# A change to a kernel

A Trainium2 kernel in raw Bass. Each change is traced through the code before it is run; then its result is given, and at the end why.

## The inputs

From the reference program:

~~~python
kernel_name = 'mk_xattn_ffn_d1_seqx_r8_9e84fe'
~~~

The reference program's inputs, by name, type and shape:

~~~text
x: float32 [4, 256, 256]
ctx_1024: float32 [4, 256, 128]
L0_xattn_Wq: float32 [256, 2048]
L0_xattn_Wk: float32 [128, 2048]
L0_xattn_Wv: float32 [128, 2048]
L0_xattn_Wo: float32 [2048, 256]
L0_xattn_gq: float32 [128]
L0_xattn_gk: float32 [128]
L0_ffn_W_fc: float32 [1024, 256]
L0_ffn_W_proj: float32 [256, 1024]
~~~

## The kernel

This version passes the check below. Parts that the changes do not touch are left out, as marked.

~~~python
import concourse.bass as bass
from concourse import mybir
from contextlib import ExitStack
def xattn_ffn(nc, x, ctx, Wq, Wk, Wv, Wo, gq, gk, W_fc, W_proj, out):
    f32 = mybir.dt.float32
    f32r = mybir.dt.float32r
    bf16 = mybir.dt.bfloat16
    ALU = mybir.AluOpType
    ACT = mybir.ActivationFunctionType
    AX = mybir.AxisListType
    P = 128
    B, SQ, DIM = x.shape
    SKV, CD = ctx.shape[1:]
    D = gq.shape[0]
    H = Wq.shape[1] // D
    HID = W_fc.shape[0]
    GROUP = 64
    NT = B * SQ // P
    KC = DIM // P
    HT = HID // P
    HALF = B * SQ // 2
    QT = SQ // P
    KT = SKV // P
    T4 = HALF // P
    PAIRS = H // 2
    STEPS = B * PAIRS
    UT = 2 * KT
    NG = 2 * KC * HID // GROUP
    SG = NG // STEPS
    EPS = 1e-5
    EPS_F = 2.0 ** -23
    CLIP = 1.00117176771164e-08
# ... lines 33 to 35 left out
    flat3 = "p a b -> p (a b)"
    es = ExitStack()
    with es:
        def sb(name, shape, dt=f32):
            return es.enter_context(nc.sbuf_tensor(name, shape, dt))
        def sem(name):
            return es.enter_context(nc.semaphore(name))
# ... lines 43 to 54 left out
        ones = sb("ones", [P, 1])
# ... lines 56 to 67 left out
        WvT = sb("WvT", [P, H, CD])
# ... lines 69 to 85 left out
        ksq = sb("ksq", [P, UT, D])
# ... lines 87 to 89 left out
        kn = sb("kn", [P, UT, D])
# ... lines 91 to 94 left out
        ql = sb("ql", [P, 2, SQ], f32r)
        qv = sb("qv", [P, UT])
        fq = sb("fq", [P, UT])
        mx = [sb(f"mx{u}", [P, QT]) for u in range(2)]
        nb = [sb(f"nb{u}", [P, QT]) for u in range(2)]
        su = [sb(f"su{u}", [P, QT]) for u in range(2)]
        rs = [sb(f"rs{u}", [P, QT]) for u in range(2)]
        Pr = [sb(f"Pr{u}", [P, QT, SKV]) for u in range(2)]
        PTh = [sb(f"PTh{u}", [P, KT, SQ], f32r) for u in range(2)]
        PTl = [sb(f"PTl{u}", [P, KT, SQ], f32r) for u in range(2)]
        Oh = [sb(f"Oh{u}", [P, SQ], f32r) for u in range(2)]
        Ol = [sb(f"Ol{u}", [P, SQ], f32r) for u in range(2)]
        hr = [Pr[0][:, :, :].rearrange(flat3), Pr[1][:, :, :].rearrange(flat3)]
        hs = [kn[:, :, :].rearrange(flat3), ksq[:, :, :].rearrange(flat3)]
        h4 = [qsq[:, :, :].rearrange(flat3), Wor[:, H // 2:H // 2 + 2, :].rearrange(flat3)]
        ha = ct[:, :, :].rearrange(flat3).rearrange("p (g t) -> p g t", g=2)
        fv = sb("fv", [P, NT])
        fr = sb("fr", [P, NT])
        yo = xn
        def bank(name):
            return es.enter_context(nc.psum_tensor(name, [P, 512], f32))
        bA = bank("bA")
        bB = bank("bB")
        bS = [bank("bS0"), bank("bS1")]
        bT = [bank("bT0"), bank("bT1")]
        bO = bank("bO")
        bY = bank("bY")
# ... lines 122 to 140 left out
        ksq_done = sem("ksq_done"); qsq_done = sem("qsq_done"); qh_done = sem("qh_done")
        pth_done = [sem("pth_done0"), sem("pth_done1")]
        kh_done = sem("kh_done"); oh_done = sem("oh_done")
        exp_done = [sem("exp_done0"), sem("exp_done1")]
        red_done = sem("red_done"); kv_done = sem("kv_done"); kn_done = sem("kn_done"); ql_done = sem("ql_done")
        ptl_done = [sem("ptl_done0"), sem("ptl_done1")]
        kl_done = sem("kl_done"); ol_done = sem("ol_done"); qv_done = sem("qv_done")
        mx_done = [sem("mx_done0"), sem("mx_done1")]
        nb_done = [sem("nb_done0"), sem("nb_done1")]
        rec_done = [sem("rec_done0"), sem("rec_done1")]
        pn_done = [sem("pn_done0"), sem("pn_done1")]
        rk_done = sem("rk_done"); fq_done = sem("fq_done"); x1_done = sem("x1_done")
        f1_done = sem("f1_done"); hr_done = sem("hr_done"); hs_done = sem("hs_done")
        sh_done = sem("sh_done"); sl_done = sem("sl_done"); h4_done = sem("h4_done"); ha_done = sem("ha_done")
        f2_done = sem("f2_done"); fs_done = sem("fs_done"); fv_done = sem("fv_done"); fr_done = sem("fr_done")
        yo_done = sem("yo_done")
        WWsteps = H // 2
        TURNS_C = NT * CD // 512
        turn_banks = [bS[0], bS[1], bT[0], bY, bS[0], bS[1]]
        wv_banks = [bS[0], bS[1], bT[0], bO]
        ww_banks = [bT[0], bO, bT[1], bY]
        wt_banks = [bS[0], bS[1], bT[0], bT[1]]
        x2_banks = [bO, bY, bT[0], bT[1]]
        sTh = WWh[:, :, :].rearrange(flat3).rearrange("p (j t) -> p j t", j=HT)
        sTl = WWl[:, :, :].rearrange(flat3).rearrange("p (j t) -> p j t", j=HT)
        h_banks = [bA, bB, bS[0]]
        f_banks = [[bS[1], bO], [bY, bT[0]]]
        fs_bank = bT[1]
        def known(n):
            return isinstance(n, int)
        block = es.enter_context(nc.Block())
        @block.sync
        def _(sp):
            def load_k(n, pair):
                if not known(n) or n >= 1:
                    sp.wait_ge(wk_done, n)
                sp.dma_start(Wkr[:, :, :].rearrange(flat3), Wk[:, bass.ds(2 * D * pair, 2 * D)]).then_inc(s_wk, 16)
            def load_q(n, pair):
                if not known(n) or n >= 1:
                    sp.wait_ge(wq_done, n)
                sp.dma_start(Wqr[:, :, :, :].rearrange("p c u d -> p c (u d)"),
                             Wq.rearrange("(c p) n -> p c n", p=P)[:, :, bass.ds(2 * D * pair, 2 * D)]).then_inc(s_wq, 16)
            sp.dma_start(xt[:, 0:QT, :], x_v[:, 0:QT, :]).then_inc(s_x[0], 16)
            sp.dma_start(ct[:, :, :], ctx_v).then_inc(s_c, 16)
            load_k(0, 0)
            load_q(0, 0)
            sp.dma_start(xt[:, QT:NT, :], x_v[:, QT:NT, :]).then_inc(s_x[1], 16)
            sp.dma_start(Wvr[:, :, :], Wv.rearrange("p (h d) -> p h d", d=D)).then_inc(s_wv, 16)
            for m in range(2):
                hs_ = slice(m * H // 2, (m + 1) * H // 2)
                sp.dma_start(Wor[:, hs_, :], Wo.rearrange("(h p) n -> p h n", p=P)[:, hs_, :]).then_inc(s_wo[m], 16)
                if m == 0:
                    load_k(1, 1)
                    load_q(1, 1)
            sp.dma_start(fpr[:, 0:NG // 2, :].rearrange(flat3).rearrange("p (j d) -> p j d", j=HT),
                         W_fc.rearrange("(j p) d -> p j d", p=P)).then_inc(s_ffn, 16)
            sp.dma_start(fpr[:, NG // 2:NG, :].rearrange(flat3).rearrange("p (t h) -> p t h", t=KC),
                         W_proj.rearrange("(t p) h -> p t h", p=P)).then_inc(s_ffn, 16)
            for b in range(B):
                f = b * PAIRS
                with sp.Fori(f + (0 if b else 2), f + PAIRS) as n:
                    load_k(n, n - f)
                    load_q(n, n - f)
            for n in range(4):
                sp.wait_ge(yo_done, n + 1)
                sp.dma_start(out_v[:, 2 * n:2 * n + 2, :], yo[:, 2 * n:2 * n + 2, :]).then_inc(s_out, 16)
            sp.wait_ge(s_out, 64)
        @block.gpsimd
        def _(gp):
            gp.memset(mhalf[:, :], -0.5).then_inc(s_mh, 1)
            gp.memset(ones[:, :], 1.0).then_inc(s_const, 1)
            gp.memset(ident[:, :], 0.0).then_inc(s_const0, 1)
            gp.memset(identb[:, :], 0.0).then_inc(s_const0, 1)
# ... lines 214 to 217 left out
            gp.wait_ge(s_mh, 1)
            def split(n, src, loaded, hi, lo, used, hi_done, done):
                if not known(n) or n >= 1:
                    gp.wait_ge(used, n)
                gp.wait_ge(loaded, 16 * (n + 1))
                gp.sem_inc(s_own, 1)
                gp.tensor_scalar(hi, src, 1.0, 1.0, ALU.mult, ALU.mult).then_inc(hi_done, 1)
                gp.wait_ge(hi_done, n + 1)
                gp.sem_inc(s_own, 1)
                gp.tensor_tensor(lo, src, hi.bitcast(f32), ALU.subtract).then_inc(done, 1)
            def split_q(n):
                flat = "p c u d -> p (c u d)"
                split(n, Wqr[:, :, :, :].rearrange(flat), s_wq, Wqh[:, :, :, :].rearrange(flat),
                      Wql[:, :, :, :].rearrange(flat), q_done, wqh_done, wq_done)
            def split_k(n):
                split(n, Wkr[:, :, :].rearrange(flat3), s_wk, Wkh[:, :, :].rearrange(flat3),
                      Wkl[:, :, :].rearrange(flat3), k_done, wkh_done, wk_done)
            def rsqrt_k(n):
                gp.wait_ge(kv_done, n + 1)
                gp.tensor_tensor(rk[:, :], kv[:, :], mhalf[:, 0:UT], ALU.pow).then_inc(rk_done, 1)
            def rsqrt_q(n):
                gp.wait_ge(qv_done, n + 1)
                gp.tensor_tensor(fq[:, :], qv[:, :], mhalf[:, 0:UT], ALU.pow).then_inc(fq_done, 1)
            def rsqrt_ln(call, b, rows=1):
                s = slice(b * QT, (b + rows) * QT)
                gp.wait_ge(s_lnv, call)
                gp.tensor_tensor(rstd[:, s], lnv[:, s], mhalf[:, 0:QT * rows], ALU.pow).then_inc(s_rstd, 1)
            def norm_p(n):
                gp.wait_ge(rec_done[0], n + 1)
                gp.sem_inc(s_own, 1)
                for t in range(QT):
                    last = gp.tensor_scalar(Pr[0][:, t, :], Pr[0][:, t, :], rs[0][:, t:t + 1], 1.0,
                                            ALU.mult, ALU.mult)
                last.then_inc(pn_done[0], 1)
            def ternary(i):
                gp.wait_ge(t_pn, i + 1)
                gp.tensor_tensor(wpos[:, :, :], wpos[:, :, :], wneg[:, :, :], ALU.subtract).then_inc(t_dif, 1)
                gp.wait_ge(t_dif, i + 1)
                gp.sem_inc(s_own, 1)
                gp.tensor_tensor(wt[:, bass.ds(SG * i, SG), :], wpos[:, :, :],
                                 gsr[:, :].unsqueeze(2).broadcast_to([P, SG, GROUP]), ALU.mult).then_inc(t_done, 1)
            rsqrt_ln(1, 0)
            split_k(0)
# ... lines 261 to 268 left out
            split_k(2)
            def body(i, ln=None):
                if not known(i) or i + 3 < STEPS:
                    split_k(i + 3)
                if not known(i) or i + 1 < STEPS:
                    rsqrt_q(i + 1)
                if not known(i) or i + 2 < STEPS:
                    split_q(i + 2)
                    rsqrt_k(i + 2)
                if not known(i) or i + 1 < STEPS:
                    norm_p(i + 1)
                ternary(i)
                if ln is not None:
                    rsqrt_ln(ln + 3, ln)
            for b in range(B):
                f = b * PAIRS
                body(f, ln=b - 1 if b else None)
                with gp.Fori(f + 1, f + PAIRS if b < B - 1 else STEPS - 3) as i:
                    body(i)
            for i in range(STEPS - 3, STEPS):
                body(i)
            rsqrt_ln(B + 2, B - 1)
            for g in range(2):
                for j in range(HT):
                    m = g * HT + j
                    gp.wait_ge(h4_done, m + 1)
                    if j == 0:
                        gp.tensor_copy(ha[:, g, :], h4[m % 2]).then_inc(ha_done, 1)
                    else:
                        gp.wait_ge(ha_done, m)
                        gp.tensor_tensor(ha[:, g, :], ha[:, g, :], h4[m % 2], ALU.add).then_inc(ha_done, 1)
                gp.wait_ge(fv_done, g + 1)
                gp.tensor_tensor(fr[:, g * T4:(g + 1) * T4], fv[:, g * T4:(g + 1) * T4], mhalf[:, 0:T4],
                                 ALU.pow).then_inc(fr_done, 1)
        @block.scalar
        def _(act):
            act.dma_start(gqt[:, :], gq.rearrange("(p o) -> p o", o=1)).then_inc(s_g, 16)
            act.dma_start(gkt[:, :], gk.rearrange("(p o) -> p o", o=1)).then_inc(s_g, 16)
            def turned(n):
                act.wait_ge(s_turn, n + 1)
                if n < TURNS_C:
                    dst = cTh[:, 4 * n:4 * n + 4, :]
                else:
                    dst = xTh[:, n - TURNS_C, :, :]
                act.activation(dst.rearrange(flat3), turn_banks[n][:, :], ACT.Copy).then_inc(s_th, 1)
            def k_square(n):
                act.wait_ge(k_done, n + 1)
                act.activation(ksq[:, :, :].rearrange(flat3), bB[:, :], ACT.Square).then_inc(ksq_done, 1)
            def q_parts(n):
                act.wait_ge(q_done, n + 1)
                act.activation(qsq[:, :, :].rearrange(flat3), bA[:, :], ACT.Square).then_inc(qsq_done, 1)
                act.activation(qh[:, :, :].rearrange(flat3), bA[:, :], ACT.Copy).then_inc(qh_done, 1)
            def pt_hi(i, u):
                act.wait_ge(pt_done[u], i + 1)
                act.activation(PTh[u][:, :, :].rearrange(flat3), bT[u][:, :], ACT.Copy).then_inc(pth_done[u], 1)
            def k_hi(n):
                act.wait_ge(kt_done, n + 1)
                act.activation(kh[:, :, :].rearrange(flat3), bT[1][:, :], ACT.Copy, scale=gg[:, 0:1]).then_inc(kh_done, 1)
            def o_hi(i, u):
                act.wait_ge(av_done, 2 * i + u + 1)
                act.activation(Oh[u][:, :], bO[:, u * SQ:(u + 1) * SQ], ACT.Copy).then_inc(oh_done, 1)
            def exps(n, u):
                act.wait_ge(nb_done[u], n + 1)
                for t in range(QT):
                    last = act.activation(Pr[u][:, t, :], bS[u][:, t * SKV:(t + 1) * SKV], ACT.Exp,
                                          bias=nb[u][:, t:t + 1], scale=fq[:, QT * u + t:QT * u + t + 1],
                                          accum_out=su[u][:, t:t + 1])
                last.then_inc(exp_done[u], 1)
            def norm_p(i):
                act.wait_ge(rec_done[1], i + 1)
                for t in range(QT):
                    last = act.activation(Pr[1][:, t, :], Pr[1][:, t, :], ACT.Copy, scale=rs[1][:, t:t + 1])
                last.then_inc(pn_done[1], 1)
            def ternary(i):
                act.wait_ge(s_ffn, 32)
                act.activation(wb[:, bass.ds(SG * i, SG), :].rearrange(flat3),
                               fpr[:, bass.ds(SG * i, SG), :].rearrange(flat3), ACT.Copy, scale=2.0).then_inc(t_wb, 1)
                act.wait_ge(t_wb, i + 1)
                for k in range(SG):
                    last = act.activation(wabs[:, k, :], wb[:, bass.ds(SG * i + k, 1), :].rearrange(flat3), ACT.Abs,
                                          accum_out=gsum[:, bass.ds(SG * i + k, 1)])
                last.then_inc(t_sum, 1)
            def wv_copy(n):
                act.wait_ge(s_wvT, n + 1)
                act.activation(WvT[:, 4 * n:4 * n + 4, :].rearrange(flat3), wv_banks[n][:, :], ACT.Copy).then_inc(s_wvc, 1)
            def ww_hi(n):
                act.wait_ge(s_ww, n + 1)
                act.activation(WWh[:, 2 * n:2 * n + 2, :].rearrange(flat3), ww_banks[n % 4][:, :],
                               ACT.Copy).then_inc(s_wwh, 1)
            act.wait_ge(s_c, 16)
            act.activation(ch[:, :, :], ct[:, :, :], ACT.Copy).then_inc(s_ch, 1)
            for n in range(TURNS_C + 1):
                turned(n)
# ... lines 362 to 379 left out
            ww_hi(7)
            def body(i):
                ahead = not known(i) or i + 1 < STEPS
                if ahead:
                    q_parts(i + 1)
                    k_hi(i + 1)
                pt_hi(i, 0)
                if not known(i) or i + 2 < STEPS:
                    k_square(i + 2)
                norm_p(i)
                ternary(i)
                o_hi(i, 0)
                pt_hi(i, 1)
                if ahead:
                    exps(i + 1, 0)
                o_hi(i, 1)
                if ahead:
                    exps(i + 1, 1)
            with act.Fori(0, STEPS - 2) as i:
                body(i)
            body(STEPS - 2)
            body(STEPS - 1)
            def weights(n):
                act.wait_ge(s_wt, n + 1)
                act.activation((w1T[:, n, :] if n < 2 else w2T[:, 4 * (n - 2):4 * (n - 2) + 4, :].rearrange(flat3)),
                               wt_banks[n][:, :].bitcast(bf16), ACT.Copy).then_inc(s_wtc[0], 1)
            def turned_2(b):
                act.wait_ge(s_turn, TURNS_C + B + b + 1)
                act.activation(xTh[:, b, :, :].rearrange(flat3), x2_banks[b][:, :], ACT.Copy).then_inc(s_th, 1)
            weights(0)
            turned_2(0)
            turned_2(1)
            weights(2)
            for m in range(2 * HT):
                if m == 2:
                    turned_2(2)
                    turned_2(3)
                act.wait_ge(f1_done, m + 1)
                act.activation(hr[m % 2], h_banks[m % 3][:, :], ACT.Relu).then_inc(hr_done, 1)
                act.wait_ge(hr_done, m + 1)
                if m >= 2:
                    act.wait_ge(sl_done, m - 1)
                act.activation(hs[m % 2], hr[m % 2], ACT.Square).then_inc(hs_done, 1)
                act.wait_ge(hs_done, m + 1)
                if m >= 2:
                    act.wait_ge(ha_done, m - 1)
                act.activation(h4[m % 2], hs[m % 2], ACT.Square).then_inc(h4_done, 1)
        @block.tensor
        def _(pe):
            def three(dst, sth, stl, mvh, mvl, start, stop, **kw):
                pe.matmul(dst, sth, mvh, start=start, stop=False, **kw)
                pe.matmul(dst, sth, mvl, start=False, stop=False, **kw)
                return pe.matmul(dst, stl, mvh, start=False, stop=stop, **kw)
            def turn_x(dst, b):
                for c in range(KC):
                    for t in range(QT):
                        last = pe.transpose(dst[:, (QT * c + t) * P:(QT * c + t + 1) * P],
                                            xn[:, QT * b + t, c * P:(c + 1) * P], ident[:, :])
                last.then_inc(s_turn, 1)
            def keys(n, b):
                pe.wait_ge(wk_done, n + 1)
                if not known(n) or n >= 1:
                    pe.wait_ge(kn_done, n)
                for t in range(KT):
                    last = three(bB[:, t * 2 * D:(t + 1) * 2 * D], cTh[:, KT * b + t, :], cTl[:, KT * b + t, :],
                                 Wkh[:, :, :].rearrange(flat3), Wkl[:, :, :].rearrange(flat3), True, True)
                last.then_inc(k_done, 1)
            def queries(n, b):
                pe.wait_ge(wq_done, n + 1)
                if not known(n) or n >= 1:
                    pe.wait_ge(qv_done, n)
                for u in range(2):
                    for c in range(KC):
                        last = three(bA[:, u * SQ:(u + 1) * SQ], Wqh[:, c, u, :], Wql[:, c, u, :],
                                     xTh[:, b, c, :], xTl[:, b, c, :], c == 0, c == KC - 1)
                last.then_inc(q_done, 1)
            def turn_p(i, u):
                pe.wait_ge(pn_done[u], i + 1)
                if u == 1 and (not known(i) or i + 1 < STEPS):
                    pe.wait_ge(kl_done, i + 2)
                elif not known(i) or i >= 1:
                    pe.wait_ge(ptl_done[u], i)
                for t in range(QT):
                    for k in range(KT):
                        last = pe.transpose(bT[u][:, k * SQ + t * P:k * SQ + (t + 1) * P],
                                            Pr[u][:, t, k * P:(k + 1) * P], ident[:, :])
                last.then_inc(pt_done[u], 1)
            def turn_k(n):
                pe.wait_ge(kn_done, n + 1)
                if not known(n) or n >= 2:
                    pe.wait_ge(ptl_done[1], n - 1)
                for t in range(KT):
                    for u in range(2):
                        last = pe.transpose(bT[1][:, u * SKV + t * P:u * SKV + (t + 1) * P], kn[:, 2 * t + u, :], ident[:, :])
                last.then_inc(kt_done, 1)
            def project(i, u, pair, start=False):
                pe.wait_ge(ol_done, 2 * i + u + 1)
                for t in range(QT):
                    s = slice(t * P, (t + 1) * P)
                    last = three(bY[:, t * DIM:(t + 1) * DIM], Oh[u][:, s], Ol[u][:, s],
                                 WWh[:, bass.ds(2 * pair + u, 1), :].rearrange(flat3),
                                 WWl[:, bass.ds(2 * pair + u, 1), :].rearrange(flat3),
                                 start and t == 0, False, skip_group_check=True)
                last.then_inc(y_done, 1)
            def attend(i, u, b):
                pe.wait_ge(ptl_done[u], i + 1)
                for k in range(KT):
                    last = three(bO[:, u * SQ:(u + 1) * SQ], ch[:, KT * b + k, :], cl[:, KT * b + k, :],
                                 PTh[u][:, k, :], PTl[u][:, k, :], k == 0, k == KT - 1)
                last.then_inc(av_done, 1)
            def sums_q(n):
                pe.wait_ge(qsq_done, n + 1)
                pe.wait_ge(ql_done, n + 1)
                for j in range(UT):
                    u, t = divmod(j, QT)
                    last = pe.matmul(bA[:, j:j + 1], qsq[:, u, t * P:(t + 1) * P], ones[:, :], start=True, stop=True)
                last.then_inc(ssq_done, 1)
            def scores(n, u):
                pe.wait_ge(kl_done, n + 1)
                if not known(n) or n >= 1:
                    pe.wait_ge(exp_done[u], n)
                for t in range(QT):
                    s = slice(t * P, (t + 1) * P)
                    last = three(bS[u][:, t * SKV:(t + 1) * SKV], qh[:, u, s], ql[:, u, s], kh[:, u, :], kl[:, u, :],
                                 True, True)
                last.then_inc(s_done[u], 1)
# ... lines 506 to 514 left out
            keys(0, 0)
            pe.wait_ge(s_tl, TURNS_C + 1)
            queries(0, 0)
            pe.wait_ge(s_wv, 16)
# ... lines 519 to 522 left out
            def wv_wo(n):
# ... lines 524 to 529 left out
                if n == 3:
                    pe.wait_ge(s_tl, TURNS_C + 2)
                if n >= 4:
                    pe.wait_ge(s_wwl, n - 3)
# ... lines 534 to 546 left out
            wv_wo(3)
            pe.wait_ge(s_tl, TURNS_C + B)
            scores(0, 0)
            scores(0, 1)
            for n in range(4, WWsteps):
                wv_wo(n)
            def body(i, b, bn, bm, pair, before, start=False):
                ahead = not known(i) or i + 1 < STEPS
                if ahead:
                    queries(i + 1, bn)
                if known(i) and i == 0:
                    pe.wait_ge(s_wwl, WWsteps)
                    pe.wait_ge(s_cl, 1)
                if before is not None:
                    project(i - 1, 1, before)
                if ahead:
                    turn_k(i + 1)
                turn_p(i, 0)
                if not known(i) or i + 2 < STEPS:
                    keys(i + 2, bm)
                if ahead:
                    sums_q(i + 1)
                    scores(i + 1, 0)
                attend(i, 0, b)
                turn_p(i, 1)
                if ahead:
                    scores(i + 1, 1)
                if start and b:
                    pe.wait_ge(x1_done, b)
                project(i, 0, pair, start)
                attend(i, 1, b)
            for b in range(B):
                f = b * PAIRS
                body(f, b, b, b, 0, PAIRS - 1 if b else None, start=True)
                with pe.Fori(f + 1, f + PAIRS - 2) as i:
                    body(i, b, b, b, i - f, i - (f + 1))
                body(f + PAIRS - 2, b, b, b + 1, PAIRS - 2, PAIRS - 3)
                body(f + PAIRS - 1, b, b + 1, b + 1, PAIRS - 1, PAIRS - 2)
            pe.wait_ge(t_done, STEPS)
            for n in range(4):
                if n >= 2:
                    pe.wait_ge(ptl_done[n - 2], STEPS)
                dst = wt_banks[n][:, :].bitcast(bf16)
                for t in range(8):
                    if n < 2:
                        src = w1b[:, t, n * P:(n + 1) * P]
                    else:
                        j, c = 4 * (n - 2) + t // 2, t % 2
                        src = w2b[:, c, j * P:(j + 1) * P]
                    last = pe.transpose(dst[:, t * P:(t + 1) * P], src, identb[:, :])
                last.then_inc(s_wt, 1)
            project(STEPS - 1, 1, PAIRS - 1)
            def turn_x2(b):
                pe.wait_ge(s_xn, B + b + 1)
                if b == 0:
                    pe.wait_ge(ol_done, 2 * STEPS)
                if b == 1:
                    pe.wait_ge(x1_done, B)
                if b >= 2:
                    pe.wait_ge(s_wtc[b - 2], 2)
                turn_x(x2_banks[b], b)
            turn_x2(0)
            turn_x2(1)
            def up(m):
                g, j = divmod(m, HT)
                if m == 0:
                    pe.wait_ge(s_wtc[0], 1)
                    pe.wait_ge(s_wtc[1], 1)
                if j == 0:
                    pe.wait_ge(s_tl, TURNS_C + B + 2 * (g + 1))
                if m == 2:
                    pe.wait_ge(s_wtc[0], 1)
                if m >= 3:
                    pe.wait_ge(hr_done, m - 2)
                dst = h_banks[m % 3][:, :].rearrange("p (r t) -> p r t", r=2)
                for c in range(KC):
                    w = w1T[:, c, j * P:(j + 1) * P]
                    pe.matmul(dst, w, xTh[:, 2 * g:2 * g + 2, c, :], start=c == 0, stop=False)
                    last = pe.matmul(dst, w, xTl[:, 2 * g:2 * g + 2, c, :], start=False, stop=c == KC - 1)
                last.then_inc(f1_done, 1)
            def down(m):
                g, j = divmod(m, HT)
                pe.wait_ge(sl_done, m + 1)
                if m == 0:
                    for q in s_wtc:
                        pe.wait_ge(q, 2)
                    pe.wait_ge(s_tl, TURNS_C + B + 1)
                if m == HT:
                    pe.wait_ge(s_tl, TURNS_C + 2 * B)
                for t in range(T4):
                    dst = f_banks[g][t // 2][:, (t % 2) * DIM:(t % 2 + 1) * DIM]
                    s = slice(t * P, (t + 1) * P)
                    for part in (sTh, sTl):
                        last = pe.matmul(dst, part[:, j, s], w2T[:, j, :], start=j == 0 and t % 2 == 0 and part is sTh,
                                         stop=False, skip_group_check=True)
                last.then_inc(f2_done, 1)
            def sums_f(g):
                pe.wait_ge(ha_done, HT * (g + 1))
                for t in range(T4):
                    col = g * T4 + t
                    last = pe.matmul(fs_bank[:, col:col + 1], ha[:, g, t * P:(t + 1) * P], ones[:, :], start=True, stop=True)
                last.then_inc(fs_done, 1)
            up(0)
            up(1)
            turn_x2(2)
            turn_x2(3)
            for m in range(2 * HT):
                if m + 2 < 2 * HT:
                    up(m + 2)
                down(m)
                if m == HT + 1:
                    sums_f(0)
            sums_f(1)
        @block.vector
        def _(dve):
            def ln_stats(b, call, rows=1):
                ts = range(b * QT, (b + rows) * QT)
                for t in ts:
                    last = dve.bn_stats(stats[:, t, :], xt[:, t, :])
                last.then_inc(s_st, 1)
                dve.wait_ge(s_st, call)
                for t in ts:
                    last = dve.bn_aggr(mv[:, t, :], stats[:, t, :])
                last.then_inc(s_mv, 1)
                dve.wait_ge(s_mv, call)
                s = slice(b * QT, (b + rows) * QT)
                dve.tensor_scalar(lnv[:, s], mv[:, s, 1], EPS, None, ALU.add).then_inc(s_lnv, 1)
            def ln_norm(b, call, rows=1):
                dve.wait_ge(s_rstd, call)
                for t in range(b * QT, (b + rows) * QT):
                    last = dve.tensor_scalar(xn[:, t, :], xt[:, t, :], mv[:, t, 0:1], rstd[:, t:t + 1],
                                             ALU.subtract, ALU.mult)
                    if t % QT == QT - 1:
                        last.then_inc(s_xn, 1)
            def low(dst, src, hi):
                return dve.tensor_tensor(dst, src, hi.bitcast(f32), ALU.subtract)
            def turned(n):
                dve.wait_ge(s_th, n + 1)
                if n < TURNS_C:
                    s = slice(4 * n, 4 * n + 4)
                    low(cTl[:, s, :].rearrange(flat3), turn_banks[n][:, :], cTh[:, s, :].rearrange(flat3)).then_inc(s_tl, 1)
                else:
                    b = n - TURNS_C
                    low(xTl[:, b, :, :].rearrange(flat3), turn_banks[n][:, :],
                        xTh[:, b, :, :].rearrange(flat3)).then_inc(s_tl, 1)
            def var_k(n):
                dve.wait_ge(ksq_done, n + 1)
                dve.tensor_reduce(ssk[:, :], ksq[:, :, :], AX.X, ALU.add).then_inc(red_done, 1)
                dve.wait_ge(red_done, n + 1)
                dve.tensor_scalar(kv[:, :], ssk[:, :], 1.0 / D, EPS, ALU.mult, ALU.add).then_inc(kv_done, 1)
            def norm_k(n):
                dve.wait_ge(rk_done, n + 1)
                dve.tensor_tensor(kn[:, :, :], bB[:, :].rearrange("p (t d) -> p t d", t=UT),
                                  rk[:, :].unsqueeze(2).broadcast_to([P, UT, D]), ALU.mult).then_inc(kn_done, 1)
            def q_lo(n):
                dve.wait_ge(qh_done, n + 1)
                low(ql[:, :, :].rearrange(flat3), bA[:, :], qh[:, :, :].rearrange(flat3)).then_inc(ql_done, 1)
            def pt_lo(i, u):
                dve.wait_ge(pth_done[u], i + 1)
                low(PTl[u][:, :, :].rearrange(flat3), bT[u][:, :], PTh[u][:, :, :].rearrange(flat3)).then_inc(ptl_done[u], 1)
            def k_lo(n):
                dve.wait_ge(kh_done, n + 1)
                dve.scalar_tensor_tensor(kl[:, :, :].rearrange(flat3), bT[1][:, :], gg[:, 0:1],
                                         kh[:, :, :].rearrange(flat3).bitcast(f32),
                                         ALU.mult, ALU.subtract).then_inc(kl_done, 1)
            def o_lo(i, u):
                dve.wait_ge(oh_done, 2 * i + u + 1)
                low(Ol[u][:, :], bO[:, u * SQ:(u + 1) * SQ], Oh[u][:, :]).then_inc(ol_done, 1)
            def var_q(n):
                dve.wait_ge(ssq_done, n + 1)
                dve.tensor_scalar(qv[:, :], bA[:, 0:UT], EPS * D, None, ALU.add).then_inc(qv_done, 1)
            def maxes(n, u):
                dve.wait_ge(s_done[u], n + 1)
                dve.tensor_reduce(mx[u][:, :], bS[u][:, :].rearrange("p (t k) -> p t k", t=QT), AX.X,
                                  ALU.max).then_inc(mx_done[u], 1)
                dve.wait_ge(mx_done[u], n + 1)
                dve.wait_ge(fq_done, n + 1)
                dve.scalar_tensor_tensor(nb[u][:, :], mx[u][:, :], -1.0, fq[:, QT * u:QT * (u + 1)],
                                         ALU.mult, ALU.mult).then_inc(nb_done[u], 1)
            def recip(n, u):
                dve.wait_ge(exp_done[u], n + 1)
                dve.reciprocal(rs[u][:, :], su[u][:, :]).then_inc(rec_done[u], 1)
            def scale_t(i):
                dve.wait_ge(t_sum, i + 1)
                if not known(i) or i >= 1:
                    dve.wait_ge(t_done, i)
                dve.tensor_scalar(gsr[:, :], gsum[:, bass.ds(SG * i, SG)], 0.5 / GROUP, CLIP,
                                  ALU.mult, ALU.max).then_inc(t_scr, 1)
            def compare_t(i):
                dve.wait_ge(t_scr, i + 1)
                w2x = wb[:, bass.ds(SG * i, SG), :]
                scale = gsr[:, :].unsqueeze(2).broadcast_to([P, SG, GROUP])
                dve.tensor_tensor(wpos[:, :, :], w2x, scale, ALU.is_gt)
                dve.scalar_tensor_tensor(wneg[:, :, :], w2x, -1.0, scale, ALU.mult, ALU.is_gt).then_inc(t_pn, 1)
            def residual(b):
                dve.wait_ge(y_done, 2 * PAIRS * (b + 1))
                dst = xt[:, QT * b:QT * (b + 1), :].rearrange(flat3)
                dve.tensor_tensor(dst, bY[:, :], dst, ALU.add).then_inc(x1_done, 1)
                dve.wait_ge(x1_done, b + 1)
# ... lines 746 to 748 left out
            dve.wait_ge(s_g, 32)
            dve.tensor_tensor(gg[:, :], gqt[:, :], gkt[:, :], ALU.mult).then_inc(s_gg, 1)
            for n in range(TURNS_C + 1):
                turned(n)
# ... lines 753 to 758 left out
            def ww_lo(n):
                dve.wait_ge(s_wwh, n + 1)
                s = slice(2 * n, 2 * n + 2)
                low(WWl[:, s, :].rearrange(flat3), ww_banks[n % 4][:, :], WWh[:, s, :].rearrange(flat3)).then_inc(s_wwl, 1)
            ww_lo(0)
            k_lo(0)
            ww_lo(1)
            var_q(0)
            dve.wait_ge(s_ch, 1)
            low(cl[:, :, :], ct[:, :, :], ch[:, :, :]).then_inc(s_cl, 1)
            for b in range(1, B):
                turned(TURNS_C + b)
# ... lines 771 to 777 left out
            for n in range(5, WWsteps):
                ww_lo(n)
            def body(i, left=None):
                ahead = not known(i) or i + 1 < STEPS
                further = not known(i) or i + 2 < STEPS
                if ahead:
                    norm_k(i + 1)
                    q_lo(i + 1)
                recip(i, 1)
                if ahead:
                    k_lo(i + 1)
                pt_lo(i, 0)
                if left is not None:
                    residual(left)
                if ahead:
                    var_q(i + 1)
                if further:
                    var_k(i + 2)
                if ahead:
                    maxes(i + 1, 0)
                o_lo(i, 0)
                pt_lo(i, 1)
                if ahead:
                    maxes(i + 1, 1)
                scale_t(i)
                compare_t(i)
                o_lo(i, 1)
                if ahead:
                    recip(i + 1, 0)
                if left is not None:
                    ln_stats(left, left + 3)
            for b in range(B):
                f = b * PAIRS
                body(f, left=b - 1 if b else None)
                end = f + PAIRS if b < B - 1 else STEPS - 2
                with dve.Fori(f + 1, end) as i:
                    body(i)
                if b:
                    ln_norm(b - 1, b + 2)
            body(STEPS - 2)
            body(STEPS - 1)
            def weights(n):
                dve.wait_ge(s_wt, n + 1)
                dve.tensor_copy((w1T[:, n, :] if n < 2 else w2T[:, 4 * (n - 2):4 * (n - 2) + 4, :].rearrange(flat3)),
                                wt_banks[n][:, :].bitcast(bf16)).then_inc(s_wtc[1], 1)
            def turned_2(b):
                dve.wait_ge(s_th, TURNS_C + B + b + 1)
                low(xTl[:, b, :, :].rearrange(flat3), x2_banks[b][:, :], xTh[:, b, :, :].rearrange(flat3)).then_inc(s_tl, 1)
            weights(1)
            residual(B - 1)
            turned_2(0)
            turned_2(1)
            weights(3)
            ln_stats(B - 1, B + 2)
            ln_norm(B - 1, B + 2)
            def finish(g):
                dve.wait_ge(fs_done, g + 1)
                dve.tensor_scalar(fv[:, g * T4:(g + 1) * T4], fs_bank[:, g * T4:(g + 1) * T4], 1.0 / HID, EPS_F,
                                  ALU.mult, ALU.add).then_inc(fv_done, 1)
                dve.wait_ge(fr_done, g + 1)
                dve.wait_ge(f2_done, HT * (g + 1))
                for t in range(T4):
                    src = f_banks[g][t // 2][:, (t % 2) * DIM:(t % 2 + 1) * DIM]
                    n = g * T4 + t
                    last = dve.scalar_tensor_tensor(yo[:, n, :], src, fr[:, n:n + 1], xt[:, n, :], ALU.mult, ALU.add)
                    if t % 2:
                        last.then_inc(yo_done, 1)
            for m in range(2 * HT):
                g, j = divmod(m, HT)
                if m == 2:
                    turned_2(2)
                    turned_2(3)
                dve.wait_ge(hs_done, m + 1)
                if g == 1:
                    dve.wait_ge(f2_done, j + 1)
                dve.tensor_copy(sTh[:, j, :], hs[m % 2]).then_inc(sh_done, 1)
                dve.wait_ge(sh_done, m + 1)
                low(sTl[:, j, :], hs[m % 2], sTh[:, j, :]).then_inc(sl_done, 1)
                if m == HT + 2:
                    finish(0)
            finish(1)
_INS = ['x', 'ctx_1024', 'L0_xattn_Wq', 'L0_xattn_Wk', 'L0_xattn_Wv', 'L0_xattn_Wo', 'L0_xattn_gq', 'L0_xattn_gk',
        'L0_ffn_W_fc', 'L0_ffn_W_proj']
def kernel(**inputs):
    import numpy as np
    import concourse.bacc as bacc
    from concourse import mybir
    from concourse.bass_utils import run_bass_kernel_spmd
    nc = bacc.Bacc("TRN2", target_bir_lowering=False, num_devices=1)
    arrays, args = {}, []
    for name in _INS:
        a = np.ascontiguousarray(inputs[name])
        arrays[f"in_{name}"] = a
        args.append(nc.dram_tensor(f"in_{name}", a.shape, mybir.dt.from_np(a.dtype), kind="ExternalInput").ap())
    args.append(nc.dram_tensor("out", arrays["in_x"].shape, mybir.dt.float32, kind="ExternalOutput").ap())
    xattn_ffn(nc, *args)
    r = run_bass_kernel_spmd(nc, [arrays], core_ids=[0])
    return r.results[0]["out"]
~~~

## The check

Each version is built for the chip and then run in the instruction-level simulator with its race detector on. The run must end, and the outputs must be finite and agree with the reference within bounds. A version can fail by a data race, a semaphore race, a deadlock, NaN or inf, wrong values, a read of memory that it has not written, or a refusal by the build. The simulator fills memory that was never written with NaN and refuses most reads of bytes that still belong to an earlier tile. The race detector takes semaphore waits and drains, with what follows from them, as order. Queue order serves between TensorE's matmuls and transposes, except in the row-tile case below; on another engine it does not order a compute instruction's write after an earlier compute instruction's read, whatever the distance. It also counts as data races, when nothing orders them, two engines on one PSUM bank and 32-partition quadrant, reads included; two matmuls from different row tiles of one tiling mode into one bank and quadrant; and two Pool instructions in which different Q7 cores both read or both write the same 16 partitions, the cores being counted from each operand's start partition. A wait on an engine's compute instruction covers its earlier compute instructions. Most reads of SBUF or PSUM bytes last written under another tensor's name are refused, padding included.

## Change 1, to the kernel above

~~~diff
--- before.py
+++ after.py
@@ -104,7 +104,6 @@
         PTl = [sb(f"PTl{u}", [P, KT, SQ], f32r) for u in range(2)]
         Oh = [sb(f"Oh{u}", [P, SQ], f32r) for u in range(2)]
         Ol = [sb(f"Ol{u}", [P, SQ], f32r) for u in range(2)]
-        hr = [Pr[0][:, :, :].rearrange(flat3), Pr[1][:, :, :].rearrange(flat3)]
         hs = [kn[:, :, :].rearrange(flat3), ksq[:, :, :].rearrange(flat3)]
         h4 = [qsq[:, :, :].rearrange(flat3), Wor[:, H // 2:H // 2 + 2, :].rearrange(flat3)]
         ha = ct[:, :, :].rearrange(flat3).rearrange("p (g t) -> p g t", g=2)
@@ -150,7 +149,7 @@
         rec_done = [sem("rec_done0"), sem("rec_done1")]
         pn_done = [sem("pn_done0"), sem("pn_done1")]
         rk_done = sem("rk_done"); fq_done = sem("fq_done"); x1_done = sem("x1_done")
-        f1_done = sem("f1_done"); hr_done = sem("hr_done"); hs_done = sem("hs_done")
+        f1_done = sem("f1_done"); hs_done = sem("hs_done")
         sh_done = sem("sh_done"); sl_done = sem("sl_done"); h4_done = sem("h4_done"); ha_done = sem("ha_done")
         f2_done = sem("f2_done"); fs_done = sem("fs_done"); fv_done = sem("fv_done"); fr_done = sem("fr_done")
         yo_done = sem("yo_done")
@@ -159,12 +158,12 @@
         turn_banks = [bS[0], bS[1], bT[0], bY, bS[0], bS[1]]
         wv_banks = [bS[0], bS[1], bT[0], bO]
         ww_banks = [bT[0], bO, bT[1], bY]
-        wt_banks = [bS[0], bS[1], bT[0], bT[1]]
-        x2_banks = [bO, bY, bT[0], bT[1]]
+        wt_banks = [bA, bB, bS[0], bS[1]]
+        x2_banks = [bS[0], bS[1], bT[0], bT[1]]
         sTh = WWh[:, :, :].rearrange(flat3).rearrange("p (j t) -> p j t", j=HT)
         sTl = WWl[:, :, :].rearrange(flat3).rearrange("p (j t) -> p j t", j=HT)
-        h_banks = [bA, bB, bS[0]]
-        f_banks = [[bS[1], bO], [bY, bT[0]]]
+        h_banks = [bA, bB, bO]
+        f_banks = [[bS[0], bS[1]], [bY, bT[0]]]
         fs_bank = bT[1]
         def known(n):
             return isinstance(n, int)
@@ -291,9 +290,11 @@
             for g in range(2):
                 for j in range(HT):
                     m = g * HT + j
+                    if m == 2 * HT - 1:
+                        break
                     gp.wait_ge(h4_done, m + 1)
                     if j == 0:
-                        gp.tensor_copy(ha[:, g, :], h4[m % 2]).then_inc(ha_done, 1)
+                        gp.tensor_scalar(ha[:, g, :], h4[m % 2], 1.0, 1.0, ALU.mult, ALU.mult).then_inc(ha_done, 1)
                     else:
                         gp.wait_ge(ha_done, m)
                         gp.tensor_tensor(ha[:, g, :], ha[:, g, :], h4[m % 2], ALU.add).then_inc(ha_done, 1)
@@ -398,7 +399,6 @@
             with act.Fori(0, STEPS - 2) as i:
                 body(i)
             body(STEPS - 2)
-            body(STEPS - 1)
             def weights(n):
                 act.wait_ge(s_wt, n + 1)
                 act.activation((w1T[:, n, :] if n < 2 else w2T[:, 4 * (n - 2):4 * (n - 2) + 4, :].rearrange(flat3)),
@@ -406,24 +406,34 @@
             def turned_2(b):
                 act.wait_ge(s_turn, TURNS_C + B + b + 1)
                 act.activation(xTh[:, b, :, :].rearrange(flat3), x2_banks[b][:, :], ACT.Copy).then_inc(s_th, 1)
-            weights(0)
-            turned_2(0)
-            turned_2(1)
-            weights(2)
-            for m in range(2 * HT):
-                if m == 2:
-                    turned_2(2)
-                    turned_2(3)
-                act.wait_ge(f1_done, m + 1)
-                act.activation(hr[m % 2], h_banks[m % 3][:, :], ACT.Relu).then_inc(hr_done, 1)
-                act.wait_ge(hr_done, m + 1)
-                if m >= 2:
-                    act.wait_ge(sl_done, m - 1)
-                act.activation(hs[m % 2], hr[m % 2], ACT.Square).then_inc(hs_done, 1)
+            def hidden(m):
+                g, j = divmod(m, HT)
                 act.wait_ge(hs_done, m + 1)
+                if g == 1:
+                    act.wait_ge(f2_done, j + 1)
+                if m == HT - 1:
+                    act.wait_ge(y_done, 2 * STEPS)
+                act.activation(sTh[:, j, :], hs[m % 2], ACT.Copy).then_inc(sh_done, 1)
                 if m >= 2:
                     act.wait_ge(ha_done, m - 1)
                 act.activation(h4[m % 2], hs[m % 2], ACT.Square).then_inc(h4_done, 1)
+            last = STEPS - 1
+            ternary(last)
+            norm_p(last)
+            weights(0)
+            turned_2(0)
+            pt_hi(last, 0)
+            turned_2(1)
+            pt_hi(last, 1)
+            weights(2)
+            o_hi(last, 0)
+            hidden(0)
+            o_hi(last, 1)
+            for m in range(1, 2 * HT):
+                hidden(m)
+                if m == 3:
+                    turned_2(2)
+                    turned_2(3)
         @block.tensor
         def _(pe):
             def three(dst, sth, stl, mvh, mvl, start, stop, **kw):
@@ -581,11 +591,19 @@
                 with pe.Fori(f + 1, f + PAIRS - 2) as i:
                     body(i, b, b, b, i - f, i - (f + 1))
                 body(f + PAIRS - 2, b, b, b + 1, PAIRS - 2, PAIRS - 3)
-                body(f + PAIRS - 1, b, b + 1, b + 1, PAIRS - 1, PAIRS - 2)
-            pe.wait_ge(t_done, STEPS)
-            for n in range(4):
+                if b < B - 1:
+                    body(f + PAIRS - 1, b, b + 1, b + 1, PAIRS - 1, PAIRS - 2)
+            last_step = STEPS - 1
+            def turn_w(n):
+                if n == 0:
+                    pe.wait_ge(t_done, STEPS // 2)
+                    pe.wait_ge(qv_done, STEPS)
+                if n == 1:
+                    pe.wait_ge(kn_done, STEPS)
+                if n == 2:
+                    pe.wait_ge(t_done, STEPS)
                 if n >= 2:
-                    pe.wait_ge(ptl_done[n - 2], STEPS)
+                    pe.wait_ge(s_tl, TURNS_C + B + n - 1)
                 dst = wt_banks[n][:, :].bitcast(bf16)
                 for t in range(8):
                     if n < 2:
@@ -595,43 +613,53 @@
                         src = w2b[:, c, j * P:(j + 1) * P]
                     last = pe.transpose(dst[:, t * P:(t + 1) * P], src, identb[:, :])
                 last.then_inc(s_wt, 1)
-            project(STEPS - 1, 1, PAIRS - 1)
             def turn_x2(b):
                 pe.wait_ge(s_xn, B + b + 1)
-                if b == 0:
-                    pe.wait_ge(ol_done, 2 * STEPS)
-                if b == 1:
-                    pe.wait_ge(x1_done, B)
-                if b >= 2:
-                    pe.wait_ge(s_wtc[b - 2], 2)
+                if b < 2:
+                    pe.wait_ge(exp_done[b], STEPS)
+                else:
+                    pe.wait_ge(ptl_done[b - 2], STEPS)
                 turn_x(x2_banks[b], b)
-            turn_x2(0)
-            turn_x2(1)
             def up(m):
                 g, j = divmod(m, HT)
-                if m == 0:
+                if m < 2:
                     pe.wait_ge(s_wtc[0], 1)
                     pe.wait_ge(s_wtc[1], 1)
                 if j == 0:
                     pe.wait_ge(s_tl, TURNS_C + B + 2 * (g + 1))
                 if m == 2:
-                    pe.wait_ge(s_wtc[0], 1)
+                    pe.wait_ge(ol_done, 2 * STEPS)
                 if m >= 3:
-                    pe.wait_ge(hr_done, m - 2)
+                    pe.wait_ge(hs_done, m - 2)
                 dst = h_banks[m % 3][:, :].rearrange("p (r t) -> p r t", r=2)
                 for c in range(KC):
                     w = w1T[:, c, j * P:(j + 1) * P]
                     pe.matmul(dst, w, xTh[:, 2 * g:2 * g + 2, c, :], start=c == 0, stop=False)
                     last = pe.matmul(dst, w, xTl[:, 2 * g:2 * g + 2, c, :], start=False, stop=c == KC - 1)
                 last.then_inc(f1_done, 1)
+            project(last_step - 1, 1, PAIRS - 2)
+            turn_w(0)
+            turn_w(1)
+            turn_x2(0)
+            turn_p(last_step, 0)
+            turn_x2(1)
+            turn_p(last_step, 1)
+            attend(last_step, 0, B - 1)
+            up(0)
+            project(last_step, 0, PAIRS - 1)
+            attend(last_step, 1, B - 1)
+            turn_w(2)
+            up(1)
+            project(last_step, 1, PAIRS - 1)
+            turn_w(3)
             def down(m):
                 g, j = divmod(m, HT)
                 pe.wait_ge(sl_done, m + 1)
                 if m == 0:
                     for q in s_wtc:
                         pe.wait_ge(q, 2)
-                    pe.wait_ge(s_tl, TURNS_C + B + 1)
                 if m == HT:
+                    pe.wait_ge(x1_done, B)
                     pe.wait_ge(s_tl, TURNS_C + 2 * B)
                 for t in range(T4):
                     dst = f_banks[g][t // 2][:, (t % 2) * DIM:(t % 2 + 1) * DIM]
@@ -641,22 +669,30 @@
                                          stop=False, skip_group_check=True)
                 last.then_inc(f2_done, 1)
             def sums_f(g):
-                pe.wait_ge(ha_done, HT * (g + 1))
+                parts = [ha[:, g, :]]
+                if g == 0:
+                    pe.wait_ge(ha_done, HT)
+                else:
+                    pe.wait_ge(ha_done, 2 * HT - 1)
+                    pe.wait_ge(h4_done, 2 * HT)
+                    parts.append(h4[(2 * HT - 1) % 2])
                 for t in range(T4):
                     col = g * T4 + t
-                    last = pe.matmul(fs_bank[:, col:col + 1], ha[:, g, t * P:(t + 1) * P], ones[:, :], start=True, stop=True)
+                    for n, part in enumerate(parts):
+                        last = pe.matmul(fs_bank[:, col:col + 1], part[:, t * P:(t + 1) * P], ones[:, :],
+                                         start=n == 0, stop=n == len(parts) - 1)
                 last.then_inc(fs_done, 1)
-            up(0)
-            up(1)
-            turn_x2(2)
-            turn_x2(3)
             for m in range(2 * HT):
                 if m + 2 < 2 * HT:
                     up(m + 2)
+                if m == 2 * HT - 1:
+                    sums_f(1)
                 down(m)
+                if m == 2:
+                    turn_x2(2)
+                    turn_x2(3)
                 if m == HT + 1:
                     sums_f(0)
-            sums_f(1)
         @block.vector
         def _(dve):
             def ln_stats(b, call, rows=1):
@@ -815,7 +851,6 @@
                 if b:
                     ln_norm(b - 1, b + 2)
             body(STEPS - 2)
-            body(STEPS - 1)
             def weights(n):
                 dve.wait_ge(s_wt, n + 1)
                 dve.tensor_copy((w1T[:, n, :] if n < 2 else w2T[:, 4 * (n - 2):4 * (n - 2) + 4, :].rearrange(flat3)),
@@ -823,39 +858,63 @@
             def turned_2(b):
                 dve.wait_ge(s_th, TURNS_C + B + b + 1)
                 low(xTl[:, b, :, :].rearrange(flat3), x2_banks[b][:, :], xTh[:, b, :, :].rearrange(flat3)).then_inc(s_tl, 1)
-            weights(1)
-            residual(B - 1)
-            turned_2(0)
-            turned_2(1)
-            weights(3)
-            ln_stats(B - 1, B + 2)
-            ln_norm(B - 1, B + 2)
-            def finish(g):
+            def square(m):
+                dve.wait_ge(f1_done, m + 1)
+                if m >= 2:
+                    dve.wait_ge(h4_done, m - 1)
+                dve.scalar_tensor_tensor(hs[m % 2], h_banks[m % 3][:, :], 0.0, h_banks[m % 3][:, :],
+                                         ALU.max, ALU.mult).then_inc(hs_done, 1)
+            def square_lo(m):
+                dve.wait_ge(sh_done, m + 1)
+                low(sTl[:, m % HT, :], hs[m % 2], sTh[:, m % HT, :]).then_inc(sl_done, 1)
+            def mean_square(g):
                 dve.wait_ge(fs_done, g + 1)
                 dve.tensor_scalar(fv[:, g * T4:(g + 1) * T4], fs_bank[:, g * T4:(g + 1) * T4], 1.0 / HID, EPS_F,
                                   ALU.mult, ALU.add).then_inc(fv_done, 1)
+            def finish(g, half):
                 dve.wait_ge(fr_done, g + 1)
                 dve.wait_ge(f2_done, HT * (g + 1))
-                for t in range(T4):
-                    src = f_banks[g][t // 2][:, (t % 2) * DIM:(t % 2 + 1) * DIM]
-                    n = g * T4 + t
+                for t in range(2):
+                    src = f_banks[g][half][:, t * DIM:(t + 1) * DIM]
+                    n = g * T4 + 2 * half + t
                     last = dve.scalar_tensor_tensor(yo[:, n, :], src, fr[:, n:n + 1], xt[:, n, :], ALU.mult, ALU.add)
-                    if t % 2:
-                        last.then_inc(yo_done, 1)
-            for m in range(2 * HT):
-                g, j = divmod(m, HT)
-                if m == 2:
+                last.then_inc(yo_done, 1)
+            last_step = STEPS - 1
+            recip(last_step, 1)
+            scale_t(last_step)
+            compare_t(last_step)
+            weights(1)
+            turned_2(0)
+            pt_lo(last_step, 0)
+            turned_2(1)
+            pt_lo(last_step, 1)
+            o_lo(last_step, 0)
+            square(0)
+            o_lo(last_step, 1)
+            square(1)
+            square_lo(0)
+            residual(B - 1)
+            ln_stats(B - 1, B + 2)
+            weights(3)
+            square(2)
+            square_lo(1)
+            ln_norm(B - 1, B + 2)
+            for m in range(2, 2 * HT):
+                if m + 1 < 2 * HT:
+                    square(m + 1)
+                square_lo(m)
+                if m == 4:
                     turned_2(2)
                     turned_2(3)
-                dve.wait_ge(hs_done, m + 1)
-                if g == 1:
-                    dve.wait_ge(f2_done, j + 1)
-                dve.tensor_copy(sTh[:, j, :], hs[m % 2]).then_inc(sh_done, 1)
-                dve.wait_ge(sh_done, m + 1)
-                low(sTl[:, j, :], hs[m % 2], sTh[:, j, :]).then_inc(sl_done, 1)
                 if m == HT + 2:
-                    finish(0)
-            finish(1)
+                    mean_square(0)
+                if m == HT + 4:
+                    finish(0, 0)
+                if m == HT + 5:
+                    finish(0, 1)
+            mean_square(1)
+            finish(1, 0)
+            finish(1, 1)
 _INS = ['x', 'ctx_1024', 'L0_xattn_Wq', 'L0_xattn_Wk', 'L0_xattn_Wv', 'L0_xattn_Wo', 'L0_xattn_gq', 'L0_xattn_gk',
         'L0_ffn_W_fc', 'L0_ffn_W_proj']
 def kernel(**inputs):
~~~

### Trace

1. Diff inventory, in order.
 - `hr` and `hr_done` are removed.
 - Banks: `wt_banks` becomes bA, bB, bS0, bS1; `x2_banks` becomes bS0, bS1, bT0, bT1; `h_banks` becomes bA, bB, bO; `f_banks[0]` becomes bS0, bS1.
 - Pool: the loop over `ha` stops before m = 15, and the first copy becomes a `tensor_scalar`.
 - ACT: `body(STEPS - 1)` is dropped and its parts are interleaved with `weights`, `turned_2` and a new `hidden(m)`.
 - PE: the last body is skipped for b = B-1. Its parts are interleaved with `turn_w`, `turn_x2` and `up`, with new waits. `sums_f(1)` takes a second operand from `h4`.
 - DVE: `body(STEPS - 1)` is dropped. `square`, `square_lo`, `mean_square` and a halved `finish` are added, and the tail is reordered.

2. Sizes. `x2_banks` has four entries, so B = 4. One bank holds `KC * QT` blocks of 128 columns, so KC = 2 and QT = 2. With `turn_banks` of six, TURNS_C = 2. `wv_banks` covers 16 heads, so H = 16, PAIRS = 8 and STEPS = 32. The w2 transposes give HT = 8 and HID = 1024, hence NG = 64 and SG = 2. The last step is 31.

3. First tail transposes. Is bA free for `turn_w(0)`? It waits `qv_done` >= 32, which `var_q(31)` gives inside DVE `body(30)`. `sums_q(31)` had already waited `qsq_done` and `ql_done`, and `q_lo` waited `qh_done`. All readers are covered. `t_done` >= 16 means 32 groups finished, exactly the W_fc half of `wt`. For bB, `kn_done` >= 32 comes from `norm_k(31)`, whose chain through `rk_done` and `kv_done` includes `k_square(31)`. Both banks are free.

4. bS0 and bS1 for `turn_x2(0)` and `turn_x2(1)`. `exp_done[b]` >= 32 is given by `exps(31, u)` in ACT `body(30)`. `exps` waited `nb_done`, which follows the max over the bank. `s_xn` >= 5 and 6 come from `ln_norm(0)` and `ln_norm(1)`. These are ordered, and xTh's last query reads precede `turn_x2(0)` on PE, so `turned_2` may overwrite it after `s_turn`.

5. Start of the last step. PE `project(30, 1, 6)` waits `ol_done` >= 62, which DVE `body(30)` reaches. It stands before `attend(31, 0)`, so bO is also drained. `turn_p(31, 0)` needs `pn_done[0]` >= 32, given by Pool `norm_p(31)` in its `body(30)`. `turn_p(31, 1)` needs `pn_done[1]` >= 32: ACT runs `ternary(31)` and then `norm_p(31)`, which waits `rec_done[1]` >= 32, and DVE's first tail call `recip(31, 1)` supplies it. ACT `ternary(31)` needs only loads and its own `t_wb`. No cycle here.

6. Next stretch, three queues side by side.
 - ACT: `weights(0)` (s_wt 1), `turned_2(0)`, `pt_hi(31,0)`, `turned_2(1)`, `pt_hi(31,1)`, `weights(2)`, `o_hi(31,0)`, `hidden(0)`, `o_hi(31,1)`.
 - DVE: `scale_t(31)`, `compare_t(31)`, `weights(1)` (s_wt 2), `turned_2(0)`, `pt_lo(31,0)`, `turned_2(1)`, `pt_lo(31,1)`, `o_lo(31,0)`, `square(0)`.
 - PE: `turn_w(0)`, `turn_w(1)`, `turn_x2(0)`, `turn_p(31,0)`, `turn_x2(1)`, `turn_p(31,1)`, `attend(31,0)`, `up(0)`, `project(31,0)`, `attend(31,1)`, `turn_w(2)`.
 Up to `pt_hi(31,1)` and `pt_lo(31,1)` each wait is met by earlier work on PE, ACT, DVE or Pool. `attend(31,0)` then gets `ptl_done[0]` = 32 and gives `av_done` = 63. `up(0)` needs both `s_wtc` >= 1 and `s_tl` >= 2+4+2 = 8, given by DVE `turned_2(1)`, so it runs.

7. Can ACT pass `weights(2)`? Its line is `act.wait_ge(s_wt, n + 1)`, that is s_wt >= 3. `turn_w` gives one increment per call: `last.then_inc(s_wt, 1)`. After `turn_w(0)` and `turn_w(1)` the value is 2. The third comes only from `turn_w(2)`, which PE issues after `project(last_step, 0, PAIRS - 1)` and `attend(last_step, 1, B - 1)`.

8. Can PE pass `project(31,0)`? It does `pe.wait_ge(ol_done, 2 * i + u + 1)`, so 63. `o_lo` increments `ol_done` once per call, with steps 0 to 30 giving 62. The 63rd is `o_lo(31,0)`, which waits `oh_done` >= 2*31+0+1 = 63. `o_hi` for steps 0 to 30 gave 62 (`act.Fori(0, STEPS - 2)` covers 0..29, then `body(30)`), and the 63rd is `o_hi(last, 0)`, placed on ACT right after `weights(2)`.

9. The cycle: ACT `weights(2)` waits for PE `turn_w(2)`. PE stands before it at `project(31,0)`, waiting for DVE `o_lo(31,0)`. DVE waits for ACT `o_hi(31,0)`, which stands behind `weights(2)`. Each engine runs its own instruction stream, so a sequencer held at a wait does not get to its later work. Could another increment break it? The printed `s_wt` increments are only those in `turn_w`. The left-out lines (partly `wv_wo`) lie before the steps, and an extra increment there would already make the old `weights` reads early. Pool increments neither `oh_done` nor `ol_done`. The cycle does not depend on timing.

10. Remaining places, briefly. `square(m)` reads one PSUM bank through both tensor inputs. The Trainium skill says that a VectorE instruction given two PSUM tensor inputs reads the second as zeros, with no error reported. That would be a second fault, of values or by refusal, if the builder checks operands. Whether the builder checks this is not shown. Both operands are `h_banks[m % 3][:, :]`, and `residual`-like forms elsewhere use one PSUM input only.

11. The step 10 concern needs weighing against the hang. If the build were to refuse two PSUM inputs, it would come first, but no printed rule says so, and the documented behaviour is a silent zero read. At run time `square(0)` sits behind `o_lo(31,0)` on DVE and is never reached. `turn_w(2)` on bS0 and `hidden(0)` are likewise unreached. Pool's `tensor_scalar` on `ha`, with two SBUF operands, matches the form used by `split` and comes later too.

12. Weighing. The wait cycle among ACT, PE and DVE at step 31 is met on every schedule, before any of the new FFN work after `up(0)`. Accesses before it are ordered by the waits in steps 3 to 5. The double PSUM operand of `square` ranks below it, leaving a smaller chance of refusal. The forecast is a deadlock, with PE at `ol_done` >= 63, ACT at `s_wt` >= 3 and DVE at `oh_done` >= 63.

Verdict before the run: it deadlocks (chance of passing: 2 in 100).

### Result

The version was refused by the build.

~~~text
AssertionError: scalar_tensor_tensor: in0 and in1 cannot both be in PSUM; an instruction reads at most one non-scalar input from PSUM (copy one to SBUF first)
  line 932, in kernel: xattn_ffn(nc, *args)
  line 696, in xattn_ffn: @block.vector
  line 892, in _: square(0)
  line 865, in square: dve.scalar_tensor_tensor(hs[m % 2], h_banks[m % 3][:, :], 0.0, h_banks[m % 3][:, :],
~~~

## Trying a fix

Step 10 found it: line 865 in `square`, reached from `square(0)` at line 892, gives `h_banks[m % 3]` as both in0 and in1. The repair stages the clamp in `hs[m % 2]`, behind `sl_done`. The cycle of step 9 is mended by moving `weights(2)`.

~~~diff
--- before.py
+++ after.py
@@ -150,5 +150,5 @@
         pn_done = [sem("pn_done0"), sem("pn_done1")]
         rk_done = sem("rk_done"); fq_done = sem("fq_done"); x1_done = sem("x1_done")
-        f1_done = sem("f1_done"); hs_done = sem("hs_done")
+        f1_done = sem("f1_done"); hr_done = sem("hr_done"); hs_done = sem("hs_done")
         sh_done = sem("sh_done"); sl_done = sem("sl_done"); h4_done = sem("h4_done"); ha_done = sem("ha_done")
         f2_done = sem("f2_done"); fs_done = sem("fs_done"); fv_done = sem("fv_done"); fr_done = sem("fr_done")
@@ -426,8 +426,8 @@
             turned_2(1)
             pt_hi(last, 1)
-            weights(2)
             o_hi(last, 0)
             hidden(0)
             o_hi(last, 1)
+            weights(2)
             for m in range(1, 2 * HT):
                 hidden(m)
@@ -863,6 +863,8 @@
                 if m >= 2:
                     dve.wait_ge(h4_done, m - 1)
-                dve.scalar_tensor_tensor(hs[m % 2], h_banks[m % 3][:, :], 0.0, h_banks[m % 3][:, :],
-                                         ALU.max, ALU.mult).then_inc(hs_done, 1)
+                    dve.wait_ge(sl_done, m - 1)
+                dve.tensor_scalar(hs[m % 2], h_banks[m % 3][:, :], 0.0, None, ALU.max).then_inc(hr_done, 1)
+                dve.wait_ge(hr_done, m + 1)
+                dve.tensor_tensor(hs[m % 2], hs[m % 2], hs[m % 2], ALU.mult).then_inc(hs_done, 1)
             def square_lo(m):
                 dve.wait_ge(sh_done, m + 1)
~~~

`square` now reads PSUM once, and its product takes only SBUF. `hr_done` orders the two halves; `sl_done` orders the overwrite after the earlier `square_lo`. ACT reaches `o_hi(31,0)` and `o_hi(31,1)` before waiting for `turn_w(2)`, so PE can get there. The new semaphore adds one count, as the passing kernel had. The remaining risk is storage shared in left-out lines, or an ordering slip in the tail. Chance of passing: 80 in 100.

The patched version passed the check.

The run confirms that the patched version builds, ends and agrees with the reference; it was not run on a chip. The patch cures the fault. It gives up the one-instruction square and `weights(2)` ahead of the last `o_hi` calls. No run tested the move of `weights(2)` or the `sl_done` wait alone. That wait matters from `square(3)` on; before `square(2)`, the `x1_done` wait in `residual` already covers `square_lo(0)`.

## Why change 1 failed

A VectorE instruction may take at most one tensor input from PSUM, as the Trainium skill's PSUM page says, and the builder enforces it. Naming one bank twice still makes two tensor inputs; the `0.0` is an immediate and does not count. The starting kernel was protected because ACT evacuated the bank with `ACT.Relu` into `hr` in SBUF and squared it from there. The value is kept by the patch: max(h, 0) times h equals the square of max(h, 0).

On a chip. The build refuses this version, so no program exists and nothing reaches a chip.

The trace in hindsight. The forecast was wrong. Step 10 found the faulty operands, but step 11 set them aside: "no printed rule says so, and the documented behaviour is a silent zero read". It also argued that `square(0)` "is never reached". Step 12 then ranked the operands below the hang. The check lists "a refusal by the build" among the ways to fail, and the limit of one PSUM tensor input is a rule that a build can test on the operands alone. Every instruction is built before any wait is executed, so a run-time hang cannot hide an operand that the build refuses.

The cycle of steps 7 to 9 holds when recounted: `s_wt` stands at 2 against 3, and `ol_done` and `oh_done` at 62 against 63. It was not run. The patched version does not have it: `o_hi(last, 0)` and `o_hi(last, 1)` now precede `weights(2)`, while `turn_w(2)` keeps its place on PE. The trace also missed that in change 1 no wait orders the write of `hs[1]` in `square(3)` after the read in `square_lo(1)`; the `sl_done` wait of the patch supplies that order.

To carry over. When a change adds or rewrites a VectorE instruction, count its tensor inputs that lie in PSUM, the same bank named twice included. Rank an operand that the build refuses ahead of a deadlock at run time, since the build meets every instruction before a wait is executed.
